# A change to a kernel

A Trainium2 kernel in raw Bass. Each change is traced through the code before it is run; then its result is given, and at the end why.

## The inputs

From the reference program:

~~~python
kernel_name = 'mk_xattn_ffn_d2_seqx_r4_8f49d8'
~~~

The reference program's inputs, by name, type and shape:

~~~text
x: float32 [8, 256, 256]
ctx_768: float32 [8, 256, 192]
mask_BxS_bf1: bool [8, 256]
mask_BxS2_bf1: bool [8, 256]
L0_xattn_Wq: float32 [256, 128]
L0_xattn_Wk: float32 [192, 128]
L0_xattn_Wv: float32 [192, 256]
L0_xattn_W_film_in: float32 [256, 512]
L0_xattn_b_film_in: float32 [512]
L0_xattn_W_film_out: float32 [256, 512]
L0_xattn_b_film_out: float32 [512]
L0_xattn_g_norm_in: float32 [256]
L0_xattn_b_norm_in: float32 [256]
L0_xattn_g_norm_out: float32 [256]
L0_xattn_b_norm_out: float32 [256]
L0_xattn_g_ffn: float32 [256]
L0_xattn_b_ffn: float32 [256]
L0_xattn_W1: float32 [256, 1024]
L0_xattn_b1: float32 [1024]
L0_xattn_W2: float32 [1024, 256]
L0_xattn_b2: float32 [256]
L0_xattn_log_dt: float32 [256]
L0_xattn_A_re: float32 [256, 64]
L0_xattn_A_im: float32 [256, 64]
L0_xattn_C_re: float32 [256, 64]
L0_xattn_C_im: float32 [256, 64]
L0_xattn_D_skip: float32 [256]
L0_xattn_mod_gate: float32 []
L0_ffn_q_nw: float32 [255, 256]
L0_ffn_q_nb: float32 [255]
L0_ffn_q_w1: float32 [256, 256, 16]
L0_ffn_q_b1: float32 [256, 16]
L0_ffn_q_w2: float32 [256, 16, 256]
L0_ffn_q_b2: float32 [256, 256]
L0_ffn_k_nw: float32 [255, 256]
L0_ffn_k_nb: float32 [255]
L0_ffn_k_w1: float32 [256, 256, 16]
L0_ffn_k_b1: float32 [256, 16]
L0_ffn_k_w2: float32 [256, 16, 256]
L0_ffn_k_b2: float32 [256, 256]
L0_ffn_v_nw: float32 [255, 256]
L0_ffn_v_nb: float32 [255]
L0_ffn_v_w1: float32 [256, 256, 16]
L0_ffn_v_b1: float32 [256, 16]
L0_ffn_v_w2: float32 [256, 16, 256]
L0_ffn_v_b2: float32 [256, 256]
L0_ffn_f_nw: float32 [255, 256]
L0_ffn_f_nb: float32 [255]
L0_ffn_f_w1: float32 [256, 256, 16]
L0_ffn_f_b1: float32 [256, 16]
L0_ffn_f_w2: float32 [256, 16, 256]
L0_ffn_f_b2: float32 [256, 256]
L1_xattn_wq: float32 [256, 256]
L1_xattn_bq: float32 [256]
L1_xattn_wk: float32 [192, 256]
L1_xattn_bk: float32 [256]
L1_xattn_wv: float32 [192, 256]
L1_xattn_bv: float32 [256]
L1_xattn_wo: float32 [256, 256]
L1_xattn_bo: float32 [256]
L1_ffn_router_w: float32 [256, 8]
L1_ffn_router_bias: float32 []
L1_ffn_gate_w: float32 [8, 256, 128]
L1_ffn_up_w: float32 [8, 256, 128]
L1_ffn_down_w: float32 [8, 128, 256]
L1_ffn_s_gate_w: float32 [256, 512]
L1_ffn_s_up_w: float32 [256, 512]
L1_ffn_s_down_w: float32 [512, 256]
~~~

## The kernel

This version passes the check below. Parts that the changes do not touch are left out, as marked.

~~~python
from contextlib import ExitStack
import numpy as np
import concourse.bass as bass
from concourse import mybir
ALU = mybir.AluOpType
ACT = mybir.ActivationFunctionType
AX_X = mybir.AxisListType.X
F32 = mybir.dt.float32
BF16 = mybir.dt.bfloat16
I32 = mybir.dt.int32
U8 = mybir.dt.uint8
P = 128
B = 8
S = 256
D = 256
DCTX = 192
CP = DCTX // 2
ST = S // P
DC = D // P
NT = B * ST
# ... lines 21 to 28 left out
NN, NL, LW, DEPTH = 255, 256, 16, 8
# ... lines 30 to 56 left out
def wait_apart(eng, handle, value):
    eng.to_reg(value)
    eng.wait_ge(handle, 1)
    eng.wait_ge(handle, value)
def in_turns(eng, step, count=B):
# ... lines 62 to 74 left out
    def mark(self, ins):
        self.n += 1
        ins.then_inc(self.s, 1)
        return self.n
    def wait(self, n=None):
# ... lines 80 to 83 left out
    def wait_apart(self):
        wait_apart(self.eng, self.s, self.base + self.n)
    def end(self):
        assert self.n == self.per, f"the turn has {self.n} steps"
class Core:
    def __init__(self, nc, ctx, dram):
        self.nc, self.ctx, self.dram, self.own = nc, ctx, dram, []
# ... lines 91 to 96 left out
        self.loads = [self.sem("x_loaded"), self.sem("ctx_loaded")]
        self.setup = self.sem("constants_set")
# ... lines 99 to 102 left out
    def sb(self, ctx, name, shape, dt=F32, side="left"):
        return ctx.enter_context(self.nc.sbuf_tensor(name, shape, dt, side=side))
    def shared(self, ctx, name, *parts):
        sizes = [[int(np.prod(shape)) for shape in part] for part in parts]
        whole = self.sb(ctx, name, [P, max(sum(n) for n in sizes)])
        views = []
        for part, n in zip(parts, sizes):
            at = 0
            for shape, k in zip(part, n):
                v = whole[:, at:at + k]
                if len(shape) == 2:
                    v = v.rearrange("p (a b) -> p a b", a=shape[0])
                if len(shape) == 3:
                    v = v.rearrange("p (a b c) -> p a b c", a=shape[0], b=shape[1])
                views.append(v)
                at += k
        return views
    def ps(self, ctx, name, shape, dt=F32):
        return ctx.enter_context(self.nc.psum_tensor(name, shape, dt))
    def sem(self, name):
        handle = self.nc.alloc_semaphore(name=name)
        self.own.append(handle)
        return handle
    def lasting_sem(self, name):
        return self.nc.alloc_semaphore(name=name)
    def phase(self, stage, *args, **kwargs):
        self.own = []
        stage(self, *args, **kwargs)
        self.nc.clear_and_free_semaphores(self.own)
        self.nc.all_engine_barrier()
    def flag(self, name, per=1):
        return Signal(self.sem(name), per)
# ... lines 135 to 145 left out
        def sb(name, shape, dt=F32):
            return core.sb(ctx, "a_" + name, shape, dt)
# ... lines 148 to 194 left out
def first_stage(core, ctx, kr, ki, weights, leaves, tokens):
    nc, dram = core.nc, core.dram
    R = H0 * ST
    HALF = R // 2
    HD = D // 2
    with ExitStack() as own:
        def sb(name, shape, dt=F32):
            return core.sb(own, name, shape, dt)
        def shared(name, *parts):
            return core.shared(own, name, *parts)
# ... lines 205 to 222 left out
        part = [part0, part1]
# ... lines 224 to 236 left out
        st, mv = sb("a_stats", [P, 2, ST, 6]), sb("a_mean_var", [P, 2, ST, 2])
# ... lines 238 to 240 left out
        xnT, qk, score = sb("a_xnT", [P, DC, S]), sb("a_qk", [P, 2, S]), sb("a_score", [P, R, S])
# ... lines 242 to 246 left out
        log_in, fields, kdft_in, x_first = (core.sem("s4_" + n) for n in (
            "log_dt_in", "fields_in", "kernel_dft_in", "x_first_in"))
        chain, tables_built, picked = (core.sem("s4_" + n) for n in ("steps", "leaf_tables", "picks"))
        asked, given, g_blank, khalf = (core.sem("s4_" + n) for n in (
            "act_asked", "act_given", "G_blank", "K_half"))
        tables, kdone, kevac, fdone, spectrum_in = (core.sem("s4_" + n) for n in (
            "tables", "k", "k_evac", "f", "spectrum_in"))
        film_set = core.sem("a_film_set")
        sig = core.flag
        masks, bias_cast, bias_rest = (core.sem("a_" + n) for n in ("masks", "bias_cast",
# ... lines 257 to 273 left out
        dn_ps, dn_sb = sig("a_down_ps"), sig("a_down")
        o_var, o_rs, o_sb, done = sig("a_o_var"), sig("a_o_rstd"), sig("a_o"), sig("a_done")
# ... lines 276 to 282 stand in the diff
            return (ksb[NA * q:NA * (q + 1)].rearrange("a (h d) c -> a h d c", h=2)[:, :, d],
                    pk[:, d, :, 2 * q:2 * q + 2].rearrange("a d h c -> a h d c"))
        with nc.Block() as block:
            @block.sync
            def _(sp):
# ... lines 288 to 304 left out
            def _(pool):
                do = Chain(pool, core.sem("a_pool_steps"))
# ... lines 307 to 334 left out
                def root(n, var, rs, i):
# ... lines 336 to 338 left out
                    pool.tensor_scalar(off[:, n, :], off[:, n, :], -1.0, None, ALU.mult
                                       ).then_inc(rs.s, 1)
# ... lines 341 to 366 left out
                def step(i):
# ... lines 368 to 371 left out
                    if has(z):
# ... lines 373 to 378 left out
                        do(pool.tensor_tensor(out[:], out[:], g_out[:].unsqueeze(1)
                                              .to_broadcast(wide), ALU.mult))
# ... lines 381 to 387 stand in the diff
                        pool.tensor_tensor(f_out[:, :, D:2 * D], f_out[:, :, D:2 * D],
# ... lines 389 to 431 left out
            def _(act):
# ... lines 433 to 467 left out
                def projected(f):
                    reached(act, xT_ps, f)
                    act.activation(xnT[:], pA[:], ACT.Copy).then_inc(xT_sb.s, 1)
# ... lines 471 to 581 left out
            def _(dve):
                do = Chain(dve, chain)
                def stats(buffer, mean_var, tiles, src, signal):
# ... lines 585 to 632 left out
                def step(i):
# ... lines 634 to 645 left out
                    if has(z):
# ... lines 647 to 651 left out
                        stats(st[:, 1], mv[:, 1], range(ST), lambda t: xr[:, t, :], o_var)
# ... lines 653 to 655 left out
                    if has(m):
# ... lines 657 to 664 left out
                        do.wait()
                        dve.tensor_tensor(x1[:], x1[:], pW[:, 0:2, 1, :], ALU.add
# ... lines 667 to 673 stand in the diff
                            eight(b, r)
                            take(r, range(R))
# ... lines 676 to 814 left out
            def _(pe):
# ... lines 816 to 825 left out
                def values(f, g):
                    at = f * S + g * P
# ... lines 828 to 876 left out
                def step(i):
# ... lines 878 to 984 left out
                    if has(m):
# ... lines 986 to 990 left out
                        for t in range(ST):
                            for part in range(2):
                                for k in range(2):
                                    last = pe.matmul(pA[:, t, :],
# ... lines 995 to 997 left out
                                                     stop=(part == 1 and k == 1))
# ... lines 999 to 1004 left out
                for i in STEPS:
                    step(i)
def standard_factors(core, pool, do, out, hold, var):
    do(rstd_of(pool, do, out, var, core.minus_half[:]))
    do(pool.tensor_tensor(hold, var, out, ALU.mult))
    do.mark(pool.tensor_tensor(hold, hold, out, ALU.mult))
    do.wait_apart()
    do(pool.tensor_scalar(hold, hold, D / (D - 1), None, ALU.mult))
    do.mark(pool.tensor_tensor(hold, hold, core.plus_half[:], ALU.pow))
# ... lines 1014 to 1019 stand in the diff
        self.factor = core.sb(ctx, "token_factor", [P, NT])
class Norms:
    def __init__(self, core, ctx, name, kinds, tiles=ST):
        self.core, self.kinds, self.tiles = core, kinds, tiles
        self.st = core.sb(ctx, name + "_stats", [P, tiles, 6])
        self.mv = core.sb(ctx, name + "_mean_var", [P, kinds, tiles, 2])
        self.rstd = core.sb(ctx, name + "_rstd", [P, kinds, tiles])
        self.half = core.sb(ctx, name + "_minus_half", [P, tiles])
        self.var = core.flag(name + "_var", kinds)
        self.rs = core.flag(name + "_rs", kinds)
    def stats(self, dve, do, n, src):
        for t in range(self.tiles):
            do.mark(dve.bn_stats(self.st[:, t, :], src(t)))
        do.wait_apart()
        for t in range(self.tiles):
            last = dve.bn_aggr(self.mv[:, n, t, :], self.st[:, t, :])
        last.then_inc(self.var.s, 1)
    def root(self, pool, do, i, n):
        reached_apart(pool, self.var, i, n + 1)
        rstd_of(pool, do, self.rstd[:, n, :], self.mv[:, n, :, 1], self.half[:]
                ).then_inc(self.rs.s, 1)
    def normal(self, dve, i, n, dst, src):
        reached(dve, self.var, i, n + 1)
        reached(dve, self.rs, i, n + 1)
        for t in range(self.tiles):
            last = dve.tensor_scalar(dst[:, t, :], src(t), self.mv[:, n, t, 0:1],
                                     self.rstd[:, n, t:t + 1], ALU.subtract, ALU.mult)
        return last
GROUP = 8
NG8 = NL // GROUP
PAIRS8 = NG8 // 2
UNITS = NT + NG8 - 1
# ... lines 1052 to 1055 left out
TOKEN = D + 1
XW = D + 4
# ... lines 1058 to 1064 stand in the diff
    def __init__(self, core, ctx):
        self.path = core.sb(ctx, "leaf_path", [P, 2, NL], BF16)
        self.table = core.sb(ctx, "leaf_table", [P, 2, NG8 + 1], BF16)
        self.tri = core.sb(ctx, "earlier_rows", [P, P], BF16)
        self.unit_leaf = core.sb(ctx, "unit_leaf", [P, NG8])
        self.group_no = core.sb(ctx, "group_no", [P, NG8])
# ... lines 1071 to 1074 left out
        self.ints = core.sb(ctx, "leaf_ints", [P, 2 + 4 + NT + 2 * NG8], I32)
        self.power = core.sb(ctx, "word_powers", [P, WORDS], I32)
        self.bit = core.sb(ctx, "word_bits", [P, WORDS])
    def build(self, pool, do):
        do(pool.memset(self.path[:], 0.0))
        for level in range(DEPTH):
            nodes = 1 << level
            for c in range(1 if level < DEPTH - 1 else 2):
                for half, sign in enumerate((-1.0, 1.0)):
                    here = self.path[:, c, :].rearrange("p (a h i) -> p a h i", a=nodes, h=2)
                    here = here[:, :, half, :]
# ... lines 1086 to 1090 left out
        for h in range(2):
            here = self.table[:, h, 0:NG8]
# ... lines 1093 to 1098 left out
        do(pool.affine_select(out=self.tri[:], in_=self.tri[:], compare_op=ALU.is_gt, fill=0.0,
                              base=0, pattern=[[1, P]], channel_multiplier=-1))
# ... lines 1101 to 1103 left out
        here = self.bit[:]
        do(pool.memset(here, 1.0))
        do(pool.affine_select(out=here, in_=here, compare_op=ALU.is_ge, fill=0.0, base=0,
                              pattern=[[-WORD, WORDS]], channel_multiplier=1))
        do(pool.affine_select(out=here, in_=here, compare_op=ALU.is_ge, fill=0.0, base=WORD - 1,
                              pattern=[[WORD, WORDS]], channel_multiplier=-1))
# ... lines 1110 to 1131 left out
class GroupWeights:
# ... lines 1133 to 1141 left out
    def load_pair(self, sp, f, pair):
        at = (f * PAIRS8 + pair) * P
# ... lines 1144 to 1149 left out
    def load_biases(self, sp):
        for f in range(4):
            at = f * PAIRS8 * P
            rows = self.rows[at:at + PAIRS8 * P, DC * GH:DC * GH + 2]
            sp.dma_start(self.b1[:, f, :].rearrange("p (g c) -> p g c", c=2),
                         rows.rearrange("(g p) c -> p g c", p=P)).then_inc(self.b1_in, 16)
class Places:
    def __init__(self, core, ctx, nf):
        self.groups = core.sb(ctx, f"groups{nf}", [P, nf, NT, NG8], BF16)
        self.earlier = core.sb(ctx, f"earlier_groups{nf}", [P, nf, NT + 1, NG8], BF16)
class Routing:
    NF = 3
    ITEMS = B + 2 * B
    def __init__(self, core, ctx, tokens, leaves, places, rows, leaf_i, nw, xnT, banks):
        self.core, self.tokens, self.leaves = core, tokens, leaves
        self.places, self.rows, self.leaf_i, self.nw, self.xnT = places, rows, leaf_i, nw, xnT
# ... lines 1166 to 1172 stand in the diff
        self.psT = psX[0][:].rearrange("p (c s) -> p c s", c=DC)
        self.psG = psX[1][:, 0:ST * (NG8 + 1)].rearrange("p (t g) -> p t g", t=ST)
        self.psL, self.psS = ([b[:].rearrange("p (c s) -> p c s", c=2) for b in part]
                              for part in (psL, psS))
        self.loaded = [core.sem(f"r_loaded{f}") for f in range(self.NF)]
        (self.ready, self.var, self.rs, self.norm, self.T_ps, self.T_sb, self.L_ps, self.side_sb,
         self.S_ps, self.leaf_sb, self.G_ps, self.G_sb, self.routed, self.leaves_known) = (
            core.sem("r_" + n) for n in ("ready", "var", "factor_out", "norm", "T_ps", "T_sb", "L_ps",
                                         "side_sb", "S_ps", "leaf_sb", "G_ps", "G_sb", "routed",
# ... lines 1182 to 1188 stand in the diff
            sp.dma_start(self.nw[:, n, :, :], dram[f"L0_ffn_{f}_nwT"]
                         .rearrange("(c p) n -> p c n", p=P)).then_inc(self.loaded[n], 16)
            nbs = dram[f"L0_ffn_{f}_nb"].rearrange("(n a) -> n a", a=1)
            sp.dma_start(self.nb[:, n, 0:1], nbs[0:P]).then_inc(self.loaded[n], 16)
# ... lines 1193 to 1202 stand in the diff
    def act_find(self, act, n):
        act.wait_ge(self.S_ps, n + 1)
# ... lines 1205 to 1208 left out
    def act(self, act):
        for i in range(self.ITEMS + 1):
            if i < B:
                self.act_turned(act, i)
# ... lines 1213 to 1234 stand in the diff
                                     ALU.subtract, ALU.mult)
        last.then_inc(self.norm, 1)
# ... lines 1237 to 1243 stand in the diff
                                  ).then_inc(self.ready, 1)
            dve.wait_ge(self.ready, 2 * (f + 1))
# ... lines 1246 to 1248 left out
        for c, k in enumerate((P, self.MASKED)):
# ... lines 1250 to 1252 left out
    def dve_take(self, dve, do, n):
# ... lines 1254 to 1256 left out
        at = slice(b * ST, (b + 1) * ST)
        do.mark(dve.tensor_copy(groups[:, f, at, :], self.psG[:, :, 0:NG8]))
        dve.tensor_copy(self.rows[:, at, leaf_at(f)], self.psG[:, :, NG8]).then_inc(self.G_sb, 1)
# ... lines 1260 to 1267 left out
    def dve_leaves(self, dve):
        dve.wait_ge(self.G_sb, self.ITEMS)
# ... lines 1270 to 1306 left out
    def pe_look_up(self, pe, n):
        pe.wait_ge(self.leaf_sb, n + 1)
        if n:
            pe.wait_ge(self.G_sb, n)
# ... lines 1311 to 1319 left out
        self.core, self.leaf_i = core, leaf_i
        self.slots = [core.sb(ctx, f"leaf_bias{n}", [P, 3, ST, D], side="right")
                      for n in range(self.AHEAD)]
# ... lines 1323 to 1336 left out
class LastBiases:
    def __init__(self, core, leaf_i, weights):
        self.core, self.leaf_i, self.weights = core, leaf_i, weights
        self.added = core.lasting_sem("last_biases_added")
    def pool_ahead(self, pool):
        for t in range(NT):
            pool.indirect_dma_start(
                self.core.x[:, t, :], None, self.core.dram["group_b2"],
                bass.IndirectOffsetOnAxis(self.leaf_i[:, t, 3:4], 0),
                compute_op=ALU.add).then_inc(self.added, 16)
    def sync_ahead(self, sp):
        self.weights.load(sp)
# ... lines 1349 to 1355 stand in the diff
            return core.sb(own, f"{name}_{n}", shape, dt)
        run = [sb(f"start{n}", [P, NG8 // 2 + NG8]) for n in range(2)]
# ... lines 1358 to 1368 stand in the diff
        psX, psH = ([core.ps(own, f"{name}_ps{w}{n}", [P, 512]) for n in range(2)] for w in "XH")
        psY = [core.ps(own, f"{name}_psY{n}", [P, 512]) for n in range(3)]
        psZ = core.ps(own, f"{name}_psZ", [P, 512])
        counted, count_in, ranked, steps_at, words_ps, words_in = (
            core.sem(f"{name}_{n}") for n in ("counted", "count_in", "ranked", "steps_at", "words_ps",
                                              "words_in"))
        slots_in, chain = core.sem(name + "_slots_in"), core.sem(name + "_steps")
        placed = [core.sem(f"{name}_placed{f}") for f in range(nf)]
        tile_in = [core.sem(f"{name}_tile_in{n}") for n in range(RING)]
        stored = [core.sem(f"{name}_stored{t}") for t in range(NT)]
        x_ps, x_sb, w_sb, h_ps, h_act, h_sb, y_ps, y_sb, blank, token_in = (
            core.sem(f"{name}_{n}") for n in ("x_ps", "x_sb", "w_sb", "h_ps", "h_act", "h_sb",
                                              "y_ps", "y_sb", "blank", "token_in"))
        route = None
        if tokens:
            route = Routing(core, own, tokens, leaves, places, rows, leaf_i, nw, xnT,
                            (psX, psH, psY[1:3]))
        pair_base = weights.loads
        weights.loads += nf
# ... lines 1388 to 1391 left out
        def last_unit(t):
            return min(t + NG8 - 1, UNITS - 1)
# ... lines 1394 to 1402 left out
        def next_group(eng, found, f, u, group):
            if u == 0:
                return 0
            at = u - 1
            bit = eng.alloc_register(f"{name}_bit{f}_{u}")
            here = eng.alloc_register(f"{name}_group{f}_{u}")
            eng.reg_alu(bit, found[f][at // WORD], at % WORD, ALU.logical_shift_right)
            eng.reg_alu(bit, bit, 1, ALU.bitwise_and)
            eng.reg_add(here, group, bit)
            return eng.snap(here, min_val=max(0, u - NT + 1), max_val=min(u, NG8 - 1))
        with nc.Block() as block:
            @block.gpsimd
            def _(pool):
                def place(f):
# ... lines 1417 to 1423 stand in the diff
                            bass.IndirectOffsetOnAxis(slot_i[:, f, t:t + 1], 0),
                            rows[:, t, 0:width(first + f)], None).then_inc(placed[f], 16)
                def give_back(f):
                    for t in range(NT):
                        pool.wait_ge(token_in, f * NT + t + 1)
                        pool.wait_ge(y_sb, no(f, last_unit(t)) + 1)
# ... lines 1430 to 1443 stand in the diff
                    give_back(f)
                for t in range(NT):
                    pool.wait_ge(stored[t], 16 * nf)
            @block.sync
            def _(sp):
                def tile(f, t):
                    n = f * NT + t
                    if t == 0:
                        sp.wait_ge(placed[f], 16 * NT)
                    if n >= RING:
                        sp.wait_ge(x_ps, n - RING + 1)
                        sp.wait_ge(token_in, n - RING + 1)
                    sp.dma_start(xs[n % RING][:, 0:width(first + f)],
                                 core.sorted_x[first + f][t * P:(t + 1) * P, :]
                                 ).then_inc(tile_in[n % RING], 16)
# ... lines 1459 to 1461 left out
                if route:
                    route.sync(sp)
# ... lines 1464 to 1480 left out
            def _(act):
# ... lines 1482 to 1530 left out
            def _(dve):
                do = Chain(dve, chain)
                LOW = NG8 // 2
                here = at[:].rearrange("p t g -> p (t g)")
                def starts(f, k):
                    if k == 0:
                        dve.wait_ge(counted, f + 1)
                        dve.tensor_copy(run[0][:, LOW + 1:], psZ[:, 0:NG8 - 1]
                                        ).then_inc(count_in, 1)
                        dve.wait_ge(count_in, f + 1)
                    for n in ((0, 1), (2, 3, 4))[k]:
                        old, new = run[n % 2], run[1 - n % 2]
                        by = 1 << n
                        do(dve.tensor_tensor(new[:, LOW:], old[:, LOW:],
                                             old[:, LOW - by:LOW - by + NG8], ALU.add))
                def steps(f, k):
                    if k == 0:
                        do(dve.tensor_scalar(reach[:], run[1][:, LOW:], -HALF_K, 1.0 / P, ALU.add,
                                             ALU.mult))
                        do(dve.tensor_scalar(reach[:], reach[:], ROUND, ROUND, ALU.add,
                                             ALU.subtract))
                        do(dve.scalar_tensor_tensor(reach[:], reach[:], float(NT - 1),
                                                    leaves.group_no[:], ALU.min, ALU.add))
                    else:
                        for j in range(2):
                            do.mark(dve.tensor_scalar(below[:, j], reach[:],
                                                      leaves.row_no[:, j:j + 1], None, ALU.is_le))
                        do.wait()
                        do(dve.tensor_reduce(passed[:], below[:], AX_X, ALU.add))
                        dve.tensor_tensor(step[:, f:f + 1], passed[:, 1:2], passed[:, 0:1],
                                          ALU.subtract).then_inc(steps_at, 1)
                def slots(f, k):
                    if k == 0:
                        dve.wait_ge(ranked, f + 1)
                        ranks = psZ if f else psY[0]
                        do(dve.tensor_tensor(at[:], ranks[:].rearrange("p (t g) -> p t g", g=NG8),
                                             run[1][:, LOW:].unsqueeze(1)
                                             .to_broadcast([P, NT, NG8]), ALU.add))
                        do(dve.tensor_tensor(here, here, places.groups[:, f]
                                             .rearrange("p t g -> p (t g)"), ALU.mult))
                    else:
                        do(dve.tensor_reduce(slot[:, f, :], at[:], AX_X, ALU.add))
                        dve.tensor_copy(slot_i[:, f, :], slot[:, f, :]).then_inc(slots_in, 1)
                def pack(f):
                    dve.wait_ge(words_ps, f + 1)
                    dve.tensor_copy(words[0:1, :, f], (psZ if f else psX[0])[0:1, 0:WORDS]
                                    ).then_inc(words_in, 1)
# ... lines 1578 to 1603 stand in the diff
                    n = no(f, u)
                    dve.wait_ge(h_act, n + 1)
                    if n >= 2:
                        dve.wait_ge(y_ps, n - 1)
                    dve.scalar_tensor_tensor(hT[n % 2][:], xT[:, DC, bass.ds(g * -P + u * P, P)],
# ... lines 1609 to 1624 stand in the diff
                if route:
                    route.dve_first(dve, do)
                    for i in range(route.ITEMS + 2):
                        if i + 2 < B:
                            route.dve_normal(dve, i + 2)
                        if i < route.ITEMS:
                            route.dve_sides(dve, i)
                        if i >= 2:
                            route.dve_take(dve, do, i - 2)
# ... lines 1634 to 1637 left out
                        if i == B + 5:
                            slots(0, 0)
                        if i == B + 6:
                            slots(0, 1)
                        if i == B + 7:
                            steps(0, 0)
                        if i == B + 8:
# ... lines 1645 to 1650 stand in the diff
                        starts(0, k)
                    for k in range(2):
                        steps(0, k)
                    for k in range(2):
                        slots(0, k)
                    pack(0)
# ... lines 1657 to 1663 left out
                order = [(f, u) for f in range(nf) for u in range(UNITS)]
                for n, (f, u) in enumerate(order):
# ... lines 1666 to 1679 left out
            def _(pe):
                def turn(f, t):
                    n = f * NT + t
                    pe.wait_ge(tile_in[n % RING], 16 * (n // RING + 1))
# ... lines 1684 to 1710 left out
                def count(f):
                    if route:
                        pe.wait_ge(route.routed, f + 1)
                    if f == 1:
                        pe.wait_ge(count_in, 1)
                    if f > 1:
                        pe.wait_ge(words_in, f)
                    pe.matmul(psZ[:, 0:NG8], core.ones_bf[:], places.earlier[:, f, NT, :],
                              start=True, stop=True).then_inc(counted, 1)
                def rank(f):
                    if f:
                        pe.wait_ge(count_in, f + 1)
                    out = psZ if f else psY[0]
                    pe.matmul(out[:], leaves.tri[:], places.groups[:, f].rearrange("p t g -> p (t g)"),
                              start=True, stop=False)
                    pe.matmul(out[:], core.ones_bf[:],
                              places.earlier[:, f, 0:NT, :].rearrange("p t g -> p (t g)"),
                              start=False, stop=True).then_inc(ranked, 1)
                def words_of(f):
# ... lines 1730 to 1732 left out
                    elif route:
                        pe.wait_ge(route.T_sb, B)
# ... lines 1735 to 1737 left out
                                         start=True, stop=True)
                    last.then_inc(words_ps, 1)
# ... lines 1740 to 1754 stand in the diff
                    for i in range(route.ITEMS + 2):
                        if i < route.ITEMS:
                            route.pe_logits(pe, i)
                        if i + 1 < B:
                            route.pe_turn(pe, i + 1)
                        if 1 <= i <= route.ITEMS:
                            route.pe_follow(pe, i - 1)
                        if i >= 2:
                            route.pe_look_up(pe, i - 2)
                        if i == B + 3:
                            count(0)
# ... lines 1766 to 1772 stand in the diff
                    words_of(0)
                found = [read_words(pe, 0)]
                pe.wait_ge(slots_in, 1)
                if route:
                    pe.wait_ge(route.G_sb, route.ITEMS)
                    pe.wait_ge(route.leaf_sb, route.ITEMS)
                    pe.wait_ge(route.side_sb, route.ITEMS)
                order = [(f, u) for f in range(nf) for u in range(UNITS)]
# ... lines 1781 to 1798 left out
def token_attention(core, leaves, weights, places, rows, leaf_i, biases):
    nc, dram = core.nc, core.dram
    MASKED, SLOTS4 = 127, 4
    with ExitStack() as own:
        def sb(n, shape, dt=F32):
            return core.sb(own, "t_" + n, shape, dt)
# ... lines 1805 to 1819 left out
        loaded, ready = core.sem("t_loaded"), core.sem("t_ready")
        qkv_in = [core.sem(f"t_qkv_in{n}") for n in range(SLOTS4)]
        whole = core.sem("t_qkv_whole")
        qk_ps, qk_sb = ([core.sem(f"t_{w}{n}") for n in "qk"] for w in ("ps_", "sb_"))
        (s_ps, max_sb, p_sb, pT_ps, pT_sb, o_ps, y_sb, kept, yT_ps, yT_sb, l_ps, side_sb,
         f_ps, leaf_sb, g_ps, g_sb) = (
            core.sem("t_" + n) for n in ("s_ps", "max_sb", "p_sb", "pT_ps", "pT_sb",
                                         "o_ps", "y_sb", "y_kept", "yT_ps", "yT_sb", "l_ps",
                                         "side_sb", "f_ps", "leaf_sb", "g_ps", "g_sb"))
        mchain, ychain, cchain = (core.sem("t_dve_" + n) for n in ("max", "y", "count"))
        QKV = 3 * 16
        with nc.Block() as block:
            @block.sync
            def _(sp):
# ... lines 1834 to 1853 left out
            def _(pool):
# ... lines 1855 to 1859 left out
            def _(act):
# ... lines 1861 to 1895 left out
            def _(dve):
# ... lines 1897 to 1905 left out
                def result(b):
# ... lines 1907 to 1909 left out
                    for t in range(ST):
                        here = rows[:, b * ST + t, 0:D]
# ... lines 1912 to 1940 left out
                def take(b):
                    do = Chain(dve, cchain, b, 3)
                    dve.wait_ge(g_ps, b + 1)
                    at = slice(b * ST, (b + 1) * ST)
                    do.mark(dve.tensor_copy(places.groups[:, 0, at, :], psG[:, :, 0:NG8]))
                    dve.tensor_copy(rows[:, at, leaf_at(3)], psG[:, :, NG8]).then_inc(g_sb, 1)
# ... lines 1947 to 1979 left out
            def _(pe):
# ... lines 1981 to 2072 left out
def past(eng, signal, count):
    if count > 0:
        eng.wait_ge(signal.s, count)
# ... lines 2076 to 2079 left out
        def sb(n, shape):
            return core.sb(ctx, "c_" + n, shape, side="right")
# ... lines 2082 to 2102 left out
def second_attention(core, weights, last, ahead):
    nc, dram = core.nc, core.dram
    PAIRS = H1 // 2
    with ExitStack() as own:
        def sb(n, shape, dt=F32):
            return core.sb(own, "c_" + n, shape, dt)
        wq, wk, wv, wo, bq, bk, bv, bo = weights.buffers
        loaded, N_LOADS = weights.loaded, weights.LOADS
        xn, xnT = sb("xn", [P, ST, D]), sb("xnT", [P, DC, S])
# ... lines 2112 to 2123 left out
        ready, blank = core.sem("c_ready"), core.sem("c_blank")
        fetched = [core.sem(f"c_fetched{b}") for b in range(B)]
# ... lines 2126 to 2134 left out
        nchain, dchain, pchain = (core.sem("c_" + n) for n in ("dve_norm", "dve", "pool"))
        READY = 1 + 4
        with nc.Block() as block:
            @block.sync
            def _(sp):
# ... lines 2140 to 2147 left out
            def _(pool):
# ... lines 2149 to 2155 left out
                def front_root(b):
                    do = Chain(pool, pchain, b, 1)
                    reached(pool, norms.var, b)
                    rstd_of(pool, do, norms.rstd[:, 0, :], norms.mv[:, 0, :, 1], norms.half[:]
                            ).then_inc(norms.rs.s, 1)
# ... lines 2161 to 2186 left out
            def _(act):
                def turned_x(b):
                    reached(act, xT_ps, b)
                    act.activation(xnT[:], psY[0][:], ACT.Copy).then_inc(xT_sb.s, 1)
# ... lines 2191 to 2232 left out
            def _(dve):
                def rows_of(b):
                    return lambda t: core.x[:, b * ST + t, :]
                def statistics(b):
# ... lines 2237 to 2245 left out
                    last.then_inc(norms.var.s, 1)
# ... lines 2247 to 2288 left out
                for t in v:
                    dve.memset(t[:], 0.0).then_inc(blank, 1)
                dve.memset(top[:], 0.0).then_inc(blank, 1)
                dve.wait_ge(blank, 3)
                for t in v:
                    dve.memset(t[:, :, :, SUM_ROW:SUM_ROW + 1], 1.0).then_inc(blank, 1)
                statistics(0)
                normalise(0)
                dve.wait_ge(blank, 5)
# ... lines 2298 to 2334 left out
            def _(pe):
# ... lines 2336 to 2344 left out
                def value_product(b):
# ... lines 2346 to 2348 left out
                    for g in range(ST):
                        for k in range(2):
                            at = b * S + g * P
# ... lines 2352 to 2354 left out
                def head_product(out, w, src, n, signal):
                    for c in range(2):
                        at = (2 * n + c) * P
# ... lines 2358 to 2513 left out
MT = 4
MS = MT * P
# ... lines 2516 to 2521 left out
        def sb(n, shape, dt=F32):
            return core.sb(ctx, "m_" + n, shape, dt)
# ... lines 2524 to 2547 left out
def moe(core, weights):
    nc, dram = core.nc, core.dram
    TURNS = B * S // MS
    with ExitStack() as own:
        def sb(n, shape, dt=F32):
            return core.sb(own, "m_" + n, shape, dt)
        gate, up, down, router, bias, lower = weights.buffers
        loaded, N_LOADS = weights.loaded, weights.LOADS
        xn, xnT = sb("xn", [P, MT, D]), sb("xnT", [P, DC, MS])
# ... lines 2557 to 2568 left out
        ready = core.sem("m_ready")
        sig = core.flag
        norm, t_ps, t_sb, r_ps, cen, exps, weights, shared, out_sb = (
# ... lines 2572 to 2575 left out
        stored = core.sem("m_stored")
        nchain, dchain, pchain = core.sem("m_dve_norm"), core.sem("m_dve"), core.sem("m_pool")
        DVE_STEPS, POOL_STEPS = 21, 1
        out = dram["out"].rearrange("b (t p) d -> p (b t) d", p=P)
        with nc.Block() as block:
            @block.sync
            def _(sp):
                with sp.Fori(0, TURNS) as i:
                    reached(sp, out_sb, i)
                    sp.dma_start(out[:, bass.ds(i * MT, MT), :], acc[:]).then_inc(stored, 16)
                sp.wait_ge(stored, 16 * TURNS)
            @block.gpsimd
            def _(pool):
# ... lines 2589 to 2595 left out
            def _(act):
# ... lines 2597 to 2618 left out
            def _(dve):
# ... lines 2620 to 2669 left out
                def step(i, b):
                    do = Chain(dve, dchain, i, DVE_STEPS)
                    product(i, 0)
                    for u in range(NU):
# ... lines 2674 to 2679 left out
                        if u == NH - 1:
                            reached(dve, d_ps, i, NH)
                            dve.wait_ge(stored, 16 * i)
                            dve.tensor_tensor(acc[:], psX[:], core.x[:, bass.ds(i * MT, MT), :],
                                              ALU.add).then_inc(shared.s, 1)
# ... lines 2685 to 2706 left out
            def _(pe):
# ... lines 2708 to 2762 left out
def program(nc, dram):
    with ExitStack() as ctx:
        core = Core(nc, ctx, dram)
        leaf_i = core.sb(ctx, "leaf_rows", [P, NT, 4], I32)
        with ExitStack() as tables:
            leaves = Leaves(core, tables)
            tokens = TokenFactors(core, tables)
# ... lines 2770 to 2774 left out
            with ExitStack() as ffn:
                weights = GroupWeights(core, ffn)
                rows = core.sb(ffn, "token_rows", [P, NT, XW])
                with ExitStack() as gathered:
                    with ExitStack() as placing:
                        places = Places(core, placing, 3)
                        biases = LeafBiases(core, gathered, leaf_i)
                        core.phase(group_products, "gq", 0, 3, leaves, weights, places, rows,
                                   biases, tokens=tokens, leaf_i=leaf_i)
# ... lines 2784 to 2862 left out
~~~

## The check

Each version is built for the chip and then run in the instruction-level simulator with its race detector on. The run must end, and the outputs must be finite and agree with the reference within bounds. A version can fail by a data race, a semaphore race, a deadlock, NaN or inf, wrong values, a read of memory that it has not written, or a refusal by the build. The simulator fills memory that was never written with NaN and refuses most reads of bytes that still belong to an earlier tile.

## Change 1, to the kernel above

~~~diff
--- before.py
+++ after.py
@@ -276,7 +276,7 @@
         n_var = sig("a_next_var")
         def has(n):
             return 0 <= n < B
-        STEPS = range(-2, B + 3)
+        STEPS = range(-2, B + 2)
         scale = float(DH0) ** -0.5
         def k_part(n, q):
             d = slice(n * HD // 2, (n + 1) * HD // 2)
@@ -381,7 +381,7 @@
                         pool.tensor_tensor(x_z, x_z, out[:], ALU.add).then_inc(done.s, 1)
                     if ST <= i + 3 < B:
                         factors(i + 3)
-                    if 0 <= i - 4 < B - 1:
+                    if 0 <= i - 4 < NEXT:
                         next_factors(i - 4)
                     if has(m):
                         reached(pool, fout_sb, m)
@@ -667,7 +667,7 @@
                                           ).then_inc(x1_sb.s, 1)
                     if ST <= i + 3 < B:
                         x_stats(i + 3)
-                    if 0 <= i - 3 < B - 1:
+                    if 0 <= i - 3 < NEXT:
                         next_stats(i - 3)
                     if has(b):
                         for r in (1, 2):
@@ -1014,6 +1014,7 @@
     do.wait_apart()
     do(rstd_of(pool, do, hold, hold, core.minus_half[:]))
     return pool.tensor_tensor(out, out, hold, ALU.mult)
+NEXT = B - 2
 class TokenFactors:
     def __init__(self, core, ctx):
         self.mv = core.sb(ctx, "token_mean_var", [P, NT, 2])
@@ -1058,7 +1059,7 @@
 def leaf_at(f):
     return (D, D + 2, D + 3, D)[f]
 def width(f):
-    return D + 2 if f in (0, 3) else XW
+    return (D + 2, D + 3, XW, D + 2)[f]
 RIGHT = 0.5
 MARGIN = DEPTH * RIGHT - 1.0
 class Leaves:
@@ -1166,7 +1167,7 @@
         def sb(n, shape, dt=F32):
             return core.sb(ctx, "r_" + n, shape, dt)
         self.nb = sb("nb", [P, self.NF, 2])
-        self.st, self.hold = sb("stats", [P, ST, 6]), sb("hold", [P, ST])
+        self.st, self.hold = sb("stats", [P, NT - NEXT * ST, 6]), sb("hold", [P, ST])
         self.side = [sb(f"side{n}", [P, 2, S], BF16) for n in range(2)]
         self.leaf = [sb(f"leaf{n}", [P, 2, S], BF16) for n in range(2)]
         psX, psL, psS = banks
@@ -1182,7 +1183,7 @@
                                          "leaves_known"))
     MASKED = 127
     def item(self, n):
-        return (n, 0) if n < B else ((n - B) // 2, 1 + (n - B) % 2)
+        return n % B, n // B
     def sync(self, sp):
         dram = self.core.dram
         for n, f in enumerate("qkv"):
@@ -1193,10 +1194,12 @@
             sp.dma_start(self.nb[0:self.MASKED, n, 1:2], nbs[P:NN]).then_inc(self.loaded[n], 16)
     def pool(self, pool):
         do = Chain(pool, self.core.sem("r_pool"))
-        q = slice((B - 1) * ST, NT)
-        wait_apart(pool, self.var, 1)
-        standard_factors(self.core, pool, do, self.tokens.factor[:, q], self.hold[:],
-                         self.tokens.mv[:, q, 1]).then_inc(self.rs, 1)
+        for b in range(NEXT, B):
+            q = slice(b * ST, (b + 1) * ST)
+            wait_apart(pool, self.var, b - NEXT + 1)
+            standard_factors(self.core, pool, do, self.tokens.factor[:, q], self.hold[:],
+                             self.tokens.mv[:, q, 1]).then_inc(self.rs, 1)
+            pool.wait_ge(self.rs, b - NEXT + 1)
     def act_turned(self, act, b):
         act.wait_ge(self.T_ps, b + 1)
         act.activation(self.xnT[:, b], self.psT, ACT.Copy).then_inc(self.T_sb, 1)
@@ -1213,22 +1216,23 @@
             if i:
                 self.act_find(act, i - 1)
     def dve_first(self, dve, do):
-        mv, last_b = self.tokens.mv, (B - 1) * ST
-        for t in range(ST):
-            do.mark(dve.bn_stats(self.st[:, t, :], self.core.x[:, last_b + t, :]))
-        do.wait_apart()
-        for t in range(ST):
-            last = dve.bn_aggr(mv[:, last_b + t, :], self.st[:, t, :])
-        last.then_inc(self.var, 1)
         self.dve_normal(dve, 0)
         self.dve_normal(dve, 1)
+        mv = self.tokens.mv
+        for t in range(NEXT * ST, NT):
+            do.mark(dve.bn_stats(self.st[:, t - NEXT * ST, :], self.core.x[:, t, :]))
+        do.wait_apart()
+        for t in range(NEXT * ST, NT):
+            last = dve.bn_aggr(mv[:, t, :], self.st[:, t - NEXT * ST, :])
+            if t % ST == ST - 1:
+                last.then_inc(self.var, 1)
         self.leaves.convert(dve, do)
         do(dve.memset(self.places.earlier[:, :, 0, :], 0.0))
         do(dve.tensor_copy(self.rows[:, :, TOKEN], self.leaves.token_no[:]))
     def dve_normal(self, dve, b):
-        if b == B - 1:
-            dve.wait_ge(self.var, 1)
-            dve.wait_ge(self.rs, 1)
+        if b >= NEXT:
+            dve.wait_ge(self.var, b - NEXT + 1)
+            dve.wait_ge(self.rs, b - NEXT + 1)
         for n in range(b * ST, (b + 1) * ST):
             last = dve.tensor_scalar(self.rows[:, n, 0:D], self.core.x[:, n, :],
                                      self.tokens.mv[:, n, 0:1], self.tokens.factor[:, n:n + 1],
@@ -1237,7 +1241,7 @@
     def dve_sides(self, dve, n):
         f = self.item(n)[1]
         nb = self.nb
-        if n == 0 or n == B or n == B + 1:
+        if n % B == 0:
             dve.wait_ge(self.loaded[f], 16 * 3)
             for c, k in enumerate((P, self.MASKED)):
                 dve.tensor_scalar(nb[0:k, f, c:c + 1], nb[0:k, f, c:c + 1], -1.0, None, ALU.mult
@@ -1349,7 +1353,7 @@
 def group_products(core, name, first, nf, leaves, weights, places, rows, beside, gelu=False,
                    tokens=None, leaf_i=None):
     nc = core.nc
-    RING, EARLY = 4, 3
+    RING, EARLY = 6, 3
     HALF_K = 0.5 * (P - 1)
     with ExitStack() as own:
         def sb(n, shape, dt=F32):
@@ -1358,11 +1362,16 @@
         reach, below = sb("reach", [P, NG8]), sb("below", [P, 2, NG8])
         passed, step = sb("passed", [P, 2]), sb("step", [P, nf])
         words = sb("words", [1, WORDS, nf], I32)
-        at, slot = sb("at", [P, NT, NG8]), sb("slot", [P, nf, NT])
+        slot = sb("slot", [P, nf, NT])
         slot_i, token_i = sb("slot_i", [P, nf, NT], I32), sb("token_i", [P, nf, NT], I32)
         xs = [sb(f"x{n}", [P, XW]) for n in range(RING)]
         xT, nw = core.shared(own, f"{name}_xT", [[DC + 1, NT * P]], [[3, DC, NN]])
-        y, xnT = core.shared(own, f"{name}_y", [[NT * D]], [[B, DC, S]])
+        if nf > 1:
+            y0, y1, xnT, at = core.shared(own, f"{name}_y", [[NT * D], [NT * D]],
+                                          [[B, DC, S], [NT, NG8]])
+            ys = [y0, y1]
+        else:
+            ys, xnT, at = [sb("y", [P, NT * D])], None, sb("at", [P, NT, NG8])
         w1 = [sb(f"w1_{n}", [P, DC, P]) for n in range(3)]
         act_h = [sb(f"act{n}", [P, P]) for n in range(2)]
         hT = [sb(f"hT{n}", [P, P]) for n in range(2)]
@@ -1417,7 +1426,7 @@
                     pool.wait_ge(slots_in, f + 1)
                     if route:
                         pool.wait_ge(route.norm, B)
-                        pool.wait_ge(route.G_sb, route.ITEMS if f else B)
+                        pool.wait_ge(route.G_sb, (f + 1) * B)
                     for t in range(NT):
                         pool.indirect_dma_start(
                             core.sorted_x[first + f],
@@ -1430,14 +1439,13 @@
                         pool.indirect_dma_start(
                             core.results[first + f],
                             bass.IndirectOffsetOnAxis(token_i[:, f, t:t + 1], 0),
-                            y[:, t * D:(t + 1) * D], None).then_inc(stored[t], 16)
+                            ys[f % 2][:, t * D:(t + 1) * D], None).then_inc(stored[t], 16)
                 if route:
                     route.pool(pool)
-                place(0)
                 for f in range(nf):
-                    if f + 1 < nf:
-                        place(f + 1)
-                    else:
+                    place(f)
+                for f in range(nf):
+                    if f + 1 == nf:
                         if route:
                             pool.wait_ge(route.leaves_known, 1)
                         beside.pool_ahead(pool)
@@ -1578,26 +1586,25 @@
                 def rank_later(f, u):
                     if f or nf == 1:
                         return
-                    for k, at_u in ((1, 1), (2, 17)):
-                        if u == at_u:
-                            starts(k, 0)
-                        if u == at_u + 1:
-                            starts(k, 1)
-                        if u == at_u + 2:
-                            steps(k, 0)
-                        if u == at_u + 3:
-                            steps(k, 1)
-                        if u == at_u + 5:
-                            slots(k, 0)
-                        if u == at_u + 6:
-                            slots(k, 1)
-                        if u == at_u + 12:
-                            pack(k)
+                    if u == 3:
+                        pack(1)
+                    if u == 6:
+                        starts(2, 0)
+                    if u == 7:
+                        starts(2, 1)
+                    if u == 8:
+                        steps(2, 0)
+                    if u == 9:
+                        steps(2, 1)
+                    if u == 11:
+                        slots(2, 0)
+                    if u == 12:
+                        slots(2, 1)
+                    if u == 17:
+                        pack(2)
                 def token(f, t):
                     n = f * NT + t
                     dve.wait_ge(tile_in[n % RING], 16 * (n // RING + 1))
-                    if f:
-                        dve.wait_ge(stored[t], 16 * f)
                     dve.tensor_copy(token_i[:, f, t:t + 1], xs[n % RING][:, TOKEN:TOKEN + 1]
                                     ).then_inc(token_in, 1)
                 def leaf_only(f, u, g):
@@ -1609,16 +1616,16 @@
                                              leaves.unit_leaf[:, bass.ds(g, 1)], act_h[n % 2][:],
                                              ALU.is_equal, ALU.mult).then_inc(h_sb, 1)
                 def clear(f, t):
-                    if f:
-                        dve.wait_ge(stored[t], 16 * f)
-                    dve.memset(y[:, t * D:(t + 1) * D], 0.0).then_inc(blank, 1)
+                    if f > 1:
+                        dve.wait_ge(stored[t], 16 * (f - 1))
+                    dve.memset(ys[f % 2][:, t * D:(t + 1) * D], 0.0).then_inc(blank, 1)
                 def add(f, u, g):
                     n = no(f, u)
                     dve.wait_ge(y_ps, n + 1)
                     if n:
                         dve.wait_ge(y_sb, n)
                     dve.wait_ge(blank, f * NT + tile_needed(u) + 1)
-                    here = y[:, bass.ds(g * -D + u * D, D)]
+                    here = ys[f % 2][:, bass.ds(g * -D + u * D, D)]
                     dve.tensor_tensor(here, psY[n % 3][:, 0:D], here, ALU.add).then_inc(y_sb, 1)
                 for r in run:
                     do(dve.memset(r[:], 0.0))
@@ -1645,6 +1652,18 @@
                             steps(0, 1)
                         if i == B + 11:
                             pack(0)
+                        if i == 2 * B + 3:
+                            starts(1, 0)
+                        if i == 2 * B + 4:
+                            starts(1, 1)
+                        if i == 2 * B + 6:
+                            slots(1, 0)
+                        if i == 2 * B + 7:
+                            slots(1, 1)
+                        if i == 2 * B + 8:
+                            steps(1, 0)
+                        if i == 2 * B + 9:
+                            steps(1, 1)
                     route.dve_leaves(dve)
                 else:
                     for k in range(2):
@@ -1740,15 +1759,13 @@
                 def rank_later(f, u):
                     if f or nf == 1:
                         return
-                    if u == 4:
-                        rank(1)
-                    if u == 12:
+                    if u == 1:
                         words_of(1)
-                    if u == 16:
+                    if u == 5:
                         count(2)
-                    if u == 20:
+                    if u == 8:
                         rank(2)
-                    if u == 28:
+                    if u == 15:
                         words_of(2)
                 if route:
                     route.pe_turn(pe, 0)
@@ -1766,7 +1783,10 @@
                             rank(0)
                         if i == B + 10:
                             words_of(0)
-                    count(1)
+                        if i == 2 * B + 3:
+                            count(1)
+                        if i == 2 * B + 5:
+                            rank(1)
                 else:
                     count(0)
                     rank(0)
~~~

### Trace

1. Hunks, in order.
- `STEPS` ends at B+1 instead of B+2. The bounds of `next_factors` and `next_stats` become `NEXT` = 6.
- `width` becomes (D+2, D+3, XW, D+2).
- `Routing.st` grows from 2 to 4 tiles, and `item` becomes f-major.
- `Routing.pool`, `dve_first` and `dve_normal` handle two batches, 6 and 7, through `var` and `rs`.
- `dve_sides` waits for loads at n = 0, 8, 16.
- `RING` goes from 4 to 6. `at` moves into the shared buffer, and `y` becomes `ys`, two halves when nf > 1.
- `place(f)` waits `G_sb` for (f+1)*B. All places now come before any give-back, which reads `ys[f % 2]`.
- `rank_later` on DVE and PE is rescheduled. Ranking of f=1 moves into the routing loop.
- `token` loses its `stored` wait. `clear` waits for 16*(f-1), and only when f > 1.

2. Does the shorter `STEPS` drop work? `next_factors(i - 4)` needs i = 4..9 for batches 0..5, and the last step is now B+1 = 9. `next_stats(i - 3)` ends at i = 8. The definition of z is not printed, so only these bounds are checked. `NEXT` is a module name read when the function runs, so its later position in the file is harmless.

3. Who supplies batches 6 and 7? `dve_first` loops t = 12..15, uses st slots 0..3, and increments `var` at t = 13 and t = 15. The pool loop takes b = 6 with q = 12..14 exclusive and var >= 1, then b = 7 with var >= 2. `hold` is reused between them, and `pool.wait_ge(self.rs, b - NEXT + 1)` orders its last read before the rewrite. `dve_normal(6)` is called at i = 4 and waits for var 1 and rs 1. `dve_normal(7)` waits for 2 and 2. `dve_normal(0)` and `(1)` use first-stage values. This closes.

4. Item order. n = 0, 7, 8, 15, 16, 23 gives (0,0), (7,0), (0,1), (7,1), (0,2), (7,2). The load waits at n%B == 0 match the first use of each f, and `ready` reaches 2, 4, 6 in that order. Part of `dve_take` is left out, including the increment of `routed`.

5. Do the scatters overlap live writes in `rows`? place(0) reads columns 0..D+1 after G_sb >= 8, while later takes write D+2 and D+3. place(1) reads through D+2 after G_sb >= 16, and the remaining takes write D+3. place(2) reads D+3 after G_sb >= 24. The new widths are what keep these apart. `leaf_at` D+2 and D+3 lie inside widths D+3 and D+4.

6. Ranking f=1 inside routing. Take 15 runs on DVE at i = 17. PE `count(1)` at i = 19 waits for routed 2 and count_in 1.
- DVE `starts(1, 0)` at i = 19 waits for counted 2, after its own take 17. At i = 19 PE needs only takes through 16 for look-up 17, so no cycle appears.
- `rank(1)` at i = 21 waits for count_in 2, given by DVE at i = 19, so psZ has been copied out first. `slots(1, 0)` at i = 22 waits for ranked 2.
- steps(1, 1) falls at i = 25, the last trip of range(26). `run[1]` is not rewritten between slots and steps.
- The waits of `words_of` are partly left out, so whether it waits for both steps and slots is not visible.

7. Ranking f=2. PE words_of(1) is at u=1 and DVE pack(1) at u=3. PE count(2) at u=5 needs words_in 2. DVE starts(2) at u=6 gives count_in 3, PE rank(2) runs at u=8, and DVE slots run at u=11 and 12. PE words_of(2) is at u=15 and pack(2) at u=17. Each wait looks back to an earlier unit. The pool now holds give_back(0) until slots_in is 3. Those DVE units wait on no give-back, since clear(0) and clear(1) do not wait for one. No cycle.

8. Storage. y0 and y1 are 4096 floats each, xnT is 8*2*256 = 4096 and lies on y0, and `at` is 512 and lies on y1. slots(2, 1), the last reader of `at`, is at f=0, u=12. clear(1, t) belongs to the next f; its exact lead is left out, but it serves y1. `ys` grows the buffer by 16 KiB, the ring adds about 2 KiB, and `at` gives back 2 KiB. The SBUF total cannot be formed. For nf = 1, `ys` has one entry and f%2 = 0.

9. Ring of 6. Tile n waits for x_ps and token_in of n-5, which covers tile n-6. Each `tile_in[n % RING]` therefore has one load in flight, and the wait 16*(n//6+1) is met by exactly its own load. `token_i[:, f, t]` is separate for each f, so the lost `stored` wait protects none of those bytes.

10. Now `stored[t]`. The pool issues, per tile and per f, a scatter from `ys[f % 2]` with `.then_inc(stored[t], 16)`. Before the change, DVE's clear(f, t) waited for 16*f, and give_back(f, t) waits for y_sb of adds that follow that clear. So the scatter of f=1 could not start before that of f=0 had counted fully. Which line orders them now? clear(1, t) has no wait, token(1, t) waits only for `tile_in`, and give_back waits only for token_in and y_sb. Pool's wait on `stored` stands after all f. So none does.

11. Follow t = 0. Scatter (0,0) is issued after y_sb reaches no(0,31)+1, and scatter (1,0) after no(1,31)+1. Both add to stored[0]. DVE's clear(2, 0) does `dve.wait_ge(stored[t], 16 * (f - 1))`, that is 16. UNITS is 16+32-1 = 47, so f=1 still has 15 units after unit 31. Unless the left-out loop clears f=2 more than 15 units ahead, scatter (1,0) can already be in flight or finished at that wait.
The 16 can then be made of increments from both scatters. The Trainium skill (DMA: Bandwidth & Descriptors) warns of exactly this: two DMAs in flight on one semaphore let a wait pass before the first has landed, and two DMAs on one queue are not completion-ordered.

12. Would y0 also be exposed? clear(2, 0) rewrites y0[0:256], which scatter (0,0) reads, guarded only by that mixed count. In practice scatter (0,0) has about a whole f of time to finish, so values would come out right. The detector, however, would see a wait at 16 that different increments can meet. The final pool wait for 48 is the full total and is sound.

13. Weighing. Routing, ranking and column widths hold as far as printed. Space and the left-out waits stay open. The certain structural defect is the lost ordering between scatters (0,t) and (1,t) on stored[t], combined with the intermediate wait of 16 at f=2. The forecast is a semaphore race, with the remaining doubt whether the detector treats scatters of one pool queue as ordered.

Verdict before the run: it fails with a semaphore race (chance of passing: 36 in 100).

### Result

The version failed with a semaphore race.

~~~text
SemaphoreRace: DVE (I-12354) waits for semaphore $143 gq_stored0 >= 16, which can be met by Pool (I-5026) (incremented it to 16) and also by Pool (I-5106) (incremented it to 32): on hardware the wait may pass after either.
~~~

## Trying a fix

Steps 10 and 11 found it: the wait for `gq_stored0 >= 16` is `clear(2, 0)` on DVE, and Pool's increments to 16 and 32 come from scatters (0,0) and (1,0). A Pool wait before each later scatter orders them without another semaphore.

~~~diff
--- before.py
+++ after.py
@@ -1437,4 +1437,6 @@
                         pool.wait_ge(token_in, f * NT + t + 1)
                         pool.wait_ge(y_sb, no(f, last_unit(t)) + 1)
+                        if f:
+                            pool.wait_ge(stored[t], 16 * f)
                         pool.indirect_dma_start(
                             core.results[first + f],
~~~

Scatter (1,t) now follows the full 16 of scatter (0,t), so its increment comes after those that `clear(2, t)` counts. Pool's wait for 32 at f=2 is likewise exact. Each wait looks only at scatters already issued, so no cycle arises, and no memory or semaphore is added. With nf = 1 nothing changes. The remaining doubt is a second fault behind this one, in the left-out lines or the shared `ys` storage. Chance of passing: 86 in 100.

The patched version passed the check.

The pass confirms the order that `pool.wait_ge(stored[t], 16 * f)` adds, in the simulator, not on a chip. It cures the fault: the 16 that `clear(2, t)` counts now belongs to scatter f=0. It gives up the overlap of a tile's scatters, and Pool's later work waits too. At f=2 it is more than needed, since `clear(2, t)` already precedes that scatter. Restoring the wait in `clear(1, t)` would undo more.

## Why change 1 failed

An increment that a wait does not count is safe when it is ordered after the wait, or after the increments that the wait counted. The Trainium skill's DMA page gives the reason: DMAs in flight on one semaphore fill each other's count. Before the change, the waits in `clear(1, t)` and `token(1, t)` supplied that order, through `y_sb` and `token_in`. A chip could clear `y0` under an unfinished scatter. That needs a very late scatter f=0 (not run).

The trace in hindsight. Step 10 decided it, by asking which line still orders scatter f=1 after scatter f=0, and step 11 followed that to the wait at f=2. Step 11 leaned on the left-out unit loop for the lead of `clear`, and step 6 on the left-out waits in `words_of`. The result settles step 13's doubt: the checker does not take the increments of these two scatters of one Pool queue on `stored[0]` as ordered. The patched version passes with `RING`, the halves of `ys`, the ranking schedule and the column widths as the change left them, so space, which step 8 could not total, suffices.

To carry over. When a buffer is doubled and the waits between passes are dropped, check every completion semaphore the passes still share: an intermediate count is sound only if the later pass's increments are ordered after that wait or after the increments it counts.
